# A change to a kernel

A Trainium2 kernel in Tile for eight cores. Each change is traced through the code before it is run; then its result is given, and at the end why.

## The inputs

From the reference program:

~~~python
kernel_name = 'mk_decoder_postln_d1_seqx_r4_2f5556'
~~~

The reference program's inputs, by name, type and shape, before any split over the cores:

~~~text
x: bfloat16 [8, 256, 512]
ctx_1024: bfloat16 [8, 256, 256]
fside_BxSx2_0: bfloat16 [8, 256, 2]
L0_attn_Wq: bfloat16 [2048, 512]
L0_attn_bq: bfloat16 [2048]
L0_attn_Wk: bfloat16 [512, 512]
L0_attn_bk: bfloat16 [512]
L0_attn_Wv: bfloat16 [512, 512]
L0_attn_bv: bfloat16 [512]
L0_attn_Wo: bfloat16 [512, 2048]
L0_xattn_Wq: bfloat16 [512, 512]
L0_xattn_Wkv: bfloat16 [256, 1024]
L0_xattn_Wout: bfloat16 [512, 512]
L0_xattn_bout: bfloat16 [512]
L0_ffn_gate_w: bfloat16 [16, 512]
L0_ffn_expert_bias: bfloat16 [16]
L0_ffn_w_gate: bfloat16 [16, 256, 512]
L0_ffn_w_up: bfloat16 [16, 256, 512]
L0_ffn_w_down: bfloat16 [16, 512, 256]
L0_ffn_sw_gate: bfloat16 [256, 512]
L0_ffn_sw_up: bfloat16 [256, 512]
L0_ffn_sw_down: bfloat16 [512, 256]
~~~

## The kernel

This version passes the check below.

~~~python
import numpy as np
import concourse.bass as bass
from concourse import mybir
from concourse.masks import make_identity
from concourse.replica_groups import get_cc_xor_peer_info
AF = mybir.ActivationFunctionType
ALU = mybir.AluOpType
BF = mybir.dt.bfloat16
F16 = mybir.dt.float16
F32 = mybir.dt.float32
PSUM = bass.MemoryType.PSUM
P = 128
ALL = ("core_a", "core_b", "hbm")
TWO_PI = float(2 * np.pi)
MAGIC = 12582912.0
SAFE = 70.0
def input_shard_spec():
    return {
        "x": (ALL, None, None),
        "ctx_1024": (ALL, None, None),
        "fside_BxSx2_0": (ALL, None, None),
    }
def _consts():
    p = np.arange(P)
    j = p % 16
    t = np.zeros((P, 16), np.float32)
    t[:, 0] = 10000.0 ** (-((j % 8) // 2) / 4.0)
    t[:, 1] = np.where(p % 2 == 0, -1.0, 1.0)
    t[:, 2] = ((p // 16) % 2 == 0).astype(np.float32)
    t[:, 3] = ((p // 16) % 2 == 1).astype(np.float32)
    t[:, 4] = -0.5
    t[p, 8 + p // 16] = 1.0
    return t
def _onehot():
    t = np.zeros((16, 16, P), np.float16)
    for e in range(16):
        t[e, e, :] = 1.0
    return t.reshape(16, 16 * P)
def kernel(tc, ins, outs):
    nc = tc.nc
    te, ve, se, ge, sp = nc.tensor, nc.vector, nc.scalar, nc.gpsimd, nc.sync
    ET = mybir.EngineType
    with (
        tc.tile_pool(name="w", bufs=1) as w,
        tc.tile_pool(name="wk2", bufs=2) as wk2,
        tc.tile_pool(name="wk3", bufs=3) as wk3,
        tc.tile_pool(name="hp", bufs=8) as hp,
        tc.tile_pool(name="hq", bufs=4) as hq,
        tc.tile_pool(name="ew", bufs=11) as ewp,
        tc.tile_pool(name="t2", bufs=11) as t2p,
        tc.tile_pool(name="b8", bufs=3) as b8p,
        tc.tile_pool(name="ps", bufs=2, space=PSUM) as ps,
    ):
        def ew(shape):
            return ewp.tile(shape, BF, name="ew", tag="ew")
        def t2(shape, dt):
            return t2p.tile(shape, dt, name="t2", tag="t2")
        def b8(shape, dt):
            return b8p.tile(shape, dt, name="b8", tag="b8")
        def psA(shape, dt=F32):
            return ps.tile(shape, dt, name="A", tag="A", bufs=2)
        def psB(shape, dt=F32):
            return ps.tile(shape, dt, name="B", tag="B", bufs=4)
        pos = w.tile([P, 2, 2], BF, name="pos")
        se.dma_start(out=pos[:], in_=ins["fside_BxSx2_0"][0].rearrange("(t p) a -> p t a", p=P))
        cst = w.tile([P, 16], F32, name="cst")
        se.dma_start(out=cst[:], in_=nc.inline_tensor(_consts(), name="cst_tab")[:, :])
        xT = t2([P, 4, 256], BF)
        sp.dma_start_transpose(out=xT[:], in_=ins["x"][0])
        brow = w.tile([1, 1536], BF, name="brow")
        se.dma_start(out=brow[:, 0:512], in_=ins["L0_attn_bk"][:].unsqueeze(0))
        se.dma_start(out=brow[:, 512:1024], in_=ins["L0_attn_bv"][:].unsqueeze(0))
        se.dma_start(out=brow[:, 1024:1536], in_=ins["L0_xattn_bout"][:].unsqueeze(0))
        bqn = w.tile([16, 128], BF, name="bqn")
        se.dma_start(out=bqn[:], in_=ins["L0_attn_bq"][:].rearrange("(h d) -> h d", h=16))
        wkvT = ew([P, 2, 4, 512])
        sp.dma_start_transpose(out=wkvT[:, 0], in_=ins["L0_attn_Wk"][:, :])
        sp.dma_start_transpose(out=wkvT[:, 1], in_=ins["L0_attn_Wv"][:, :])
        wqT = [ew([P, 2, 4, 512]) for i in range(2)]
        for i in range(4):
            sp.dma_start_transpose(out=wqT[i // 2][:, i % 2], in_=ins["L0_attn_Wq"][i * 512:(i + 1) * 512, :])
        woT = [ew([P, 8, 512]) for i in range(2)]
        for i in range(4):
            sp.dma_start_transpose(out=woT[i // 2][:, (i % 2) * 4:(i % 2) * 4 + 4, :], in_=ins["L0_attn_Wo"][:, i * 512:(i + 1) * 512])
        ctxT = w.tile([P, 2, 256], BF, name="ctxT")
        sp.dma_start_transpose(out=ctxT[:], in_=ins["ctx_1024"][0])
        wx = ew([P, 4096])
        wkv = wx[:, 0:2048].rearrange("p (a f) -> p a f", a=2)
        sp.dma_start(out=wkv, in_=ins["L0_xattn_Wkv"][:, :].rearrange("(a p) f -> p a f", p=P))
        xwq = wx[:, 2048:4096].rearrange("p (a f) -> p a f", a=4)
        sp.dma_start(out=xwq, in_=ins["L0_xattn_Wq"][:, :].rearrange("(a p) f -> p a f", p=P))
        wy = ew([P, 4096])
        wout = wy[:, 0:2048].rearrange("p (a f) -> p a f", a=4)
        sp.dma_start(out=wout, in_=ins["L0_xattn_Wout"][:, :].rearrange("(a p) f -> p a f", p=P))
        xwS = wy[:, 2048:4096].rearrange("p (a f) -> p a f", a=4)
        gwT = w.tile([P, 4, 16], BF, name="gwT")
        sp.dma_start_transpose(out=gwT[:], in_=ins["L0_ffn_gate_w"][:, :])
        ebias = w.tile([P, 16], BF, name="ebias")
        sp.dma_start(out=ebias[:], in_=ins["L0_ffn_expert_bias"][:].unsqueeze(0).to_broadcast([P, 16]))
        oh = w.tile([16, 16, P], F16, name="oh")
        sp.dma_start(out=oh[:].rearrange("p a b -> p (a b)"), in_=nc.inline_tensor(_onehot(), name="oh_tab")[:, :])
        swg = w.tile([P, 4, 256], BF, name="swg")
        swu = w.tile([P, 4, 256], BF, name="swu")
        swd = w.tile([P, 2, 512], BF, name="swd")
        sp.dma_start_transpose(out=swg[:], in_=ins["L0_ffn_sw_gate"][:, :])
        sp.dma_start_transpose(out=swu[:], in_=ins["L0_ffn_sw_up"][:, :])
        sp.dma_start_transpose(out=swd[:], in_=ins["L0_ffn_sw_down"][:, :])
        wz = w.tile([P, 512], BF, name="wz")
        ve.memset(wz[:], 0.0)
        idb = w.tile([P, P], BF, name="idb")
        make_identity(nc, idb[:])
        idh = w.tile([P, P], F16, name="idh")
        ge.tensor_copy(idh[:], idb[:])
        ones = w.tile([1, 256], BF, name="ones")
        ve.memset(ones[:], 1.0)
        on128 = w.tile([P, P], BF, name="on128")
        ve.memset(on128[:], 1.0)
        va = w.tile([P, 2, 4, 129], F16, name="va")
        ge.memset(va[:, :, :, 128:129], 1.0)
        vx = w.tile([P, 2, 32, 17], F16, name="vx")
        ge.memset(vx[:, :, :, 16:17], 1.0)
        def ln_stats(src):
            st = wk3.tile([P, 6], F32, name="st")
            ve.bn_stats(st[:], src)
            mv = wk3.tile([P, 2], F32, name="mv")
            ve.bn_aggr(mv[:], st[:])
            rs = wk3.tile([P, 1], F32, name="rs")
            ve.tensor_scalar(rs[:], mv[:, 1:2], 1e-5, None, op0=ALU.add)
            ge.tensor_tensor(rs[:], rs[:], cst[:, 4:5], op=ALU.pow)
            return mv, rs
        def ln_hilo(src, hi, lo, act=False):
            mv, rs = ln_stats(src)
            xf = wk2.tile([P, 512], F32, name="xf", tag="xf")
            if act:
                nm = wk3.tile([P, 1], F32, name="nm")
                ve.scalar_tensor_tensor(nm[:], mv[:, 0:1], -1.0, rs[:], op0=ALU.mult, op1=ALU.mult)
                ve.tensor_scalar(hi, src, mv[:, 0:1], rs[:], op0=ALU.subtract, op1=ALU.mult)
                se.activation(xf[:], src, AF.Identity, scale=rs[:], bias=nm[:])
            else:
                ve.tensor_scalar(hi, src, mv[:, 0:1], rs[:], op0=ALU.subtract, op1=ALU.mult)
                ve.tensor_scalar(xf[:], src, mv[:, 0:1], rs[:], op0=ALU.subtract, op1=ALU.mult)
            ge.tensor_tensor(lo, xf[:], hi, op=ALU.subtract)
        def transpose_to(dst, src, t, pool=None):
            tp = (pool or psB)([P, 4, P], F16)
            for k in range(4):
                te.transpose(tp[:, k, :], src[:, t, k * P:(k + 1) * P], idh[:])
            ve.tensor_copy(dst[:, :, t * P:(t + 1) * P], tp[:])
        region = tc.manual_schedule(engines={ET.PE, ET.Activation, ET.DVE, ET.Pool})
        region.__enter__()
        warm = psB([P, 512])
        for i in range(9):
            te.matmul(warm[:], lhsT=wz[:, 0:P], rhs=wz[:], start=True, stop=True)
        prep = w.tile([P, 2, 8, 2, 8], BF, name="prep")
        for t in range(2):
            for a in range(2):
                ge.tensor_copy(prep[:, t, :, a, :], pos[:, t, a:a + 1].unsqueeze(2).to_broadcast([P, 8, 8]))
        pp = psB([P, 2, P], BF)
        for t in range(2):
            te.transpose(pp[:, t, :], prep[:, t].rearrange("p a b c -> p (a b c)"), idb[:])
        ang = t2([P, 2, 256], F32)
        ve.tensor_scalar(ang[:, 0, :], pp[:].rearrange("p a b -> p (a b)"), cst[:, 0:1], float(np.pi / 2), op0=ALU.mult, op1=ALU.add)
        ve.tensor_scalar(ang[:, 1, :], pp[:].rearrange("p a b -> p (a b)"), cst[:, 0:1], None, op0=ALU.mult)
        nrev = t2([P, 2, 256], F32)
        ve.tensor_scalar(nrev[:], ang[:], 1.0 / TWO_PI, MAGIC, op0=ALU.mult, op1=ALU.add)
        ve.tensor_scalar(nrev[:], nrev[:], -MAGIC, None, op0=ALU.add)
        ve.scalar_tensor_tensor(ang[:], nrev[:], -TWO_PI, ang[:], op0=ALU.mult, op1=ALU.add)
        lim = float(np.float32(3.1415925))
        ve.tensor_scalar(ang[:], ang[:], lim, -lim, op0=ALU.min, op1=ALU.max)
        CS = w.tile([P, 2, 256], F32, name="CS")
        se.activation(CS[:], ang[:], AF.Sin)
        ge.tensor_scalar(CS[:, 1, :], CS[:, 1, :], cst[:, 1:2], 0.0, op0=ALU.mult, op1=ALU.add)
        bqp = psB([P, 16], BF)
        te.transpose(bqp[:], bqn[:], idb[0:16, 0:16])
        nbq = w.tile([P, 16], F32, name="nbq")
        bq1 = w.tile([P, 16], F32, name="bq1")
        ve.tensor_scalar(nbq[:], bqp[:], -1.0, None, op0=ALU.mult)
        ve.tensor_scalar(bq1[:], bqp[:], 1.0, None, op0=ALU.add)
        sk = t2([P, 2, 512], BF)
        for t in range(2):
            kp = psB([P, 512])
            te.matmul(kp[:], lhsT=ones[:, 0:128], rhs=brow[:, 0:512], start=True, stop=False)
            for k in range(4):
                te.matmul(kp[:], lhsT=xT[:, k, t * P:(t + 1) * P], rhs=wkvT[:, 0, k, :], start=False, stop=k == 3)
            m_ = hq.tile([P, 512], BF, name="hq", tag="hq")
            se.activation(m_[:], kp[:], AF.Relu, scale=-1.0)
            e_ = hq.tile([P, 512], BF, name="hq", tag="hq")
            se.activation(e_[:], m_[:], AF.Exp, scale=-1.0)
            ve.scalar_tensor_tensor(sk[:, t, :], kp[:], 1.0, e_[:], op0=ALU.add, op1=ALU.max)
        for t in range(2):
            vp = psB([P, 512])
            te.matmul(vp[:], lhsT=ones[:, 0:128], rhs=brow[:, 512:1024], start=True, stop=False)
            for k in range(4):
                te.matmul(vp[:], lhsT=xT[:, k, t * P:(t + 1) * P], rhs=wkvT[:, 1, k, :], start=False, stop=k == 3)
            ve.tensor_copy(va[:, t, :, 0:128], vp[:].rearrange("p (g e) -> p g e", g=4))
        sq = b8([P, 16, 256], BF)
        aT = b8([P, 16, 256], F16)
        kv = w.tile([P, 4, 129], BF, name="kv")
        ats = {}
        qst = {}
        def q_mm(i):
            qp = psA([P, 4, 256])
            e_ = wk2.tile([P, 4, 256], BF, name="qe")
            m_ = wk2.tile([P, 4, 256], BF, name="qm")
            for f in range(4):
                for k in range(4):
                    te.matmul(qp[:, f, :], lhsT=wqT[i // 2][:, i % 2, k, f * P:(f + 1) * P], rhs=xT[:, k, :], start=k == 0, stop=k == 3)
            for f in range(4):
                h = i * 4 + f
                se.activation(m_[:, f, :], qp[:, f, :], AF.Relu, scale=-1.0, bias=nbq[:, h:h + 1])
            for f in (0, 2):
                se.activation(e_[:, f:f + 2, :], m_[:, f:f + 2, :], AF.Exp, scale=-1.0)
            qst[i] = (qp, e_)
        def q_fin(i):
            qp, e_ = qst[i]
            for f in range(4):
                h = i * 4 + f
                ve.scalar_tensor_tensor(sq[:, h, :], qp[:, f, :], bq1[:, h:h + 1], e_[:, f, :], op0=ALU.add, op1=ALU.max)
        def kv_all():
            for g in range(4):
                kvp = psB([P, 129])
                for t in range(2):
                    te.matmul(kvp[:], lhsT=sk[:, t, g * P:(g + 1) * P], rhs=va[:, t, g, :], start=t == 0, stop=t == 1)
                ve.tensor_copy(kv[:, g, :], kvp[:])
        def attn_mm(i):
            np_ = psB([P, 2, 4])
            for t in range(2):
                for j in range(4):
                    te.matmul(np_[:, t, j:j + 1], lhsT=sq[:, 4 * i + j, t * P:(t + 1) * P], rhs=kv[:, i, 128:129], start=True, stop=True)
            rec = wk2.tile([P, 2, 4, 1], F32, name="rec")
            ve.tensor_scalar(rec[:, :, :, 0], np_[:], 1e-6, None, op0=ALU.add)
            ve.reciprocal(rec[:], rec[:])
            for t in range(2):
                ap_ = psB([P, 4, P])
                for j in range(4):
                    te.matmul(ap_[:, j, :], lhsT=sq[:, 4 * i + j, t * P:(t + 1) * P], rhs=kv[:, i, 0:128], start=True, stop=True)
                at = hp.tile([P, 4, P], F16, name="h", tag="h")
                ve.tensor_tensor(at[:], ap_[:], rec[:, t].to_broadcast([P, 4, P]), op=ALU.mult)
                ats[i, t] = at
        def attn_tr(i):
            for t in range(2):
                tp = psB([P, 4, P], F16)
                for j in range(4):
                    te.transpose(tp[:, j, :], ats[i, t][:, j, :], idh[:])
                dst = aT[:, 4 * i:4 * i + 4, t * P:(t + 1) * P]
                if t == 0:
                    ve.tensor_copy(dst, tp[:])
                else:
                    se.copy(dst, tp[:])
        wkS = t2([P, 2, 512], BF)
        def swap(dst, src):
            v0 = src.rearrange("p a (f two) -> p a f two", two=2)
            v1 = dst.rearrange("p a (f two) -> p a f two", two=2)
            ge.tensor_copy(v1[:, :, :, 0], v0[:, :, :, 1])
            ge.tensor_copy(v1[:, :, :, 1], v0[:, :, :, 0])
        kM = [w.tile([P, 4, 256], F16, name=f"kM{o}") for o in range(2)]
        kr = t2([P, 4, 256], F16)
        def ctx_k(c):
            rp = psB([P, 2, 256])
            for s, l_ in enumerate((wkv, wkS)):
                for k in range(2):
                    te.matmul(rp[:, s, :], lhsT=l_[:, k, c * P:(c + 1) * P], rhs=ctxT[:, k, :], start=k == 0, stop=k == 1)
            t12 = wk3.tile([P, 2, 256], F16, name="t12")
            ve.tensor_tensor(t12[:], rp[:], CS[:], op=ALU.mult)
            ve.tensor_tensor(kr[:, c, :], t12[:, 0, :], t12[:, 1, :], op=ALU.add)
        kb = w.tile([P, 4, 8], F16, name="kb")
        def k_mask():
            for o in range(2):
                ve.tensor_scalar(kM[o][:], kr[:], cst[:, 2 + o:3 + o], None, op0=ALU.mult)
        def k_bound():
            kmx = w.tile([P, 4], F32, name="kmx")
            ve.tensor_reduce(kmx[:], kr[:], axis=mybir.AxisListType.X, op=ALU.max, apply_absolute_value=True)
            ve.tensor_tensor(kb[:], cst[:, 8:16].unsqueeze(1).to_broadcast([P, 4, 8]), kmx[:].unsqueeze(2).to_broadcast([P, 4, 8]), op=ALU.mult)
        def ctx_v(t):
            vp = psB([P, 512])
            for k in range(2):
                te.matmul(vp[:], lhsT=ctxT[:, k, t * P:(t + 1) * P], rhs=wkv[:, k, 512:1024], start=k == 0, stop=k == 1)
            se.copy(vx[:, t, :, 0:16], vp[:].rearrange("p (h d) -> p h d", d=16))
        wo_ps = {}
        def wo(t, i):
            if i == 0:
                wo_ps[t] = psB([P, 512])
                for k in range(4):
                    te.matmul(wo_ps[t][:, k * P:(k + 1) * P], lhsT=xT[:, k, t * P:(t + 1) * P], rhs=idb[:], start=k == 0, stop=False)
            for h in range(4 * i, 4 * i + 4):
                te.matmul(wo_ps[t][:], lhsT=aT[:, h, t * P:(t + 1) * P], rhs=woT[h // 8][:, h % 8, :], start=False, stop=h == 15)
        x1h = t2([P, 2, 512], F16)
        x1l = t2([P, 2, 512], F16)
        x1T = t2([P, 4, 256], F16)
        q_mm(0)
        kv_all()
        q_fin(0)
        q_mm(1)
        attn_mm(0)
        q_fin(1)
        q_mm(2)
        attn_tr(0)
        q_mm(3)
        attn_mm(1)
        q_fin(2)
        wo(0, 0)
        attn_tr(1)
        attn_mm(2)
        swap(wkS[:], wkv[:, :, 0:512])
        swap(xwS, xwq)
        q_fin(3)
        wo(0, 1)
        ctx_v(0)
        attn_tr(2)
        ctx_v(1)
        attn_mm(3)
        wo(0, 2)
        ctx_k(0)
        attn_tr(3)
        ctx_k(1)
        ctx_k(2)
        ctx_k(3)
        k_mask()
        k_bound()
        wo(0, 3)
        ln_hilo(wo_ps[0][:], x1h[:, 0, :], x1l[:, 0, :], act=True)
        wo(1, 0)
        wo(1, 1)
        wo(1, 2)
        transpose_to(x1T, x1h, 0, psA)
        eg, eu, ed = {}, {}, {}
        def load_experts(k):
            g_, u_, d_ = ew([P, 4, 1024]), ew([P, 4, 1024]), ew([P, 2, 2048])
            sp.dma_start_transpose(out=g_[:], in_=ins["L0_ffn_w_gate"][4 * k:4 * k + 4].rearrange("e i h -> (e i) h"))
            sp.dma_start_transpose(out=u_[:], in_=ins["L0_ffn_w_up"][4 * k:4 * k + 4].rearrange("e i h -> (e i) h"))
            sp.dma_start_transpose(out=d_[:], in_=ins["L0_ffn_w_down"][4 * k:4 * k + 4].rearrange("e h i -> (e h) i"))
            eg[k], eu[k], ed[k] = g_, u_, d_
        for k in range(4):
            load_experts(k)
        qr = t2([P, 4, 256], F16)
        ob = t2([P, 2, 512], F16)
        oT = t2([P, 4, 256], F16)
        def qproj(t, cc, pool=None):
            ts = slice(t * P, (t + 1) * P)
            rp = (pool or psB)([P, 2, 2, P])
            for c2 in range(2):
                c = cc * 2 + c2
                for s, l_ in enumerate((xwq, xwS)):
                    for k in range(4):
                        te.matmul(rp[:, c2, s, :], lhsT=l_[:, k, c * P:(c + 1) * P], rhs=x1T[:, k, ts], start=k == 0, stop=k == 3)
            t12 = wk3.tile([P, 2, 2, P], F16, name="t12")
            ve.tensor_tensor(t12[:], rp[:], CS[:, :, ts].unsqueeze(1).to_broadcast([P, 2, 2, P]), op=ALU.mult)
            ve.tensor_tensor(qr[:, cc * 2:cc * 2 + 2, ts], t12[:, :, 0, :], t12[:, :, 1, :], op=ALU.add)
        gsc = w.tile([P, 2], F32, name="gsc")
        gfl = w.tile([P, 2], F32, name="gfl")
        gi = w.tile([P, 1], mybir.dt.int32, name="gi")
        gps = {}
        def guard_bound(t):
            ts = slice(t * P, (t + 1) * P)
            aq = wk3.tile([P, 4, P], F16, name="aq", tag="t12")
            if t == 0:
                se.activation(aq[:], qr[:, :, ts], AF.Abs)
            else:
                ve.scalar_tensor_tensor(aq[:], qr[:, :, ts], -1.0, qr[:, :, ts], op0=ALU.mult, op1=ALU.max)
            gp_ = psB([P, 33])
            for c in range(4):
                te.matmul(gp_[:, c * 8:c * 8 + 8], lhsT=aq[:, c, :], rhs=kb[:, c, :], start=True, stop=True)
            bm = wk3.tile([P, 1], F32, name="bm")
            ve.reduce_max(bm[:], gp_[:, 0:32], axis=mybir.AxisListType.X)
            vi = wk3.tile([P, 1], BF, name="vi")
            ve.tensor_scalar(vi[:], bm[:], 4.0 * SAFE, None, op0=ALU.is_gt)
            gps[t] = (gp_, vi)
        def guard_count(t):
            gp_, vi = gps[t]
            te.matmul(gp_[:, 32:33], lhsT=on128[:], rhs=vi[:], start=True, stop=True)
            ve.tensor_scalar(gsc[:, t:t + 1], gp_[:, 32:33], 0.5, 0.25, op0=ALU.is_lt, op1=ALU.mult)
            ve.tensor_scalar(gfl[:, t:t + 1], gp_[:, 32:33], 0.5, None, op0=ALU.is_gt)
            if t == 1:
                ve.tensor_tensor(gi[:], gfl[:, 0:1], gfl[:, 1:2], op=ALU.add)
        O = {}
        PTs = {}
        def logits(t, c, rr, warmers):
            ts = slice(t * P, (t + 1) * P)
            L = psA([P, 2, 2, 2, P])
            for i in range(warmers):
                te.matmul(L[:, 0].rearrange("p a b c -> p (a b c)"), lhsT=wz[:, 0:P], rhs=wz[:], start=True, stop=True)
            for o in range(2):
                for kt in range(2):
                    for r2 in range(2):
                        r = rr * 2 + r2
                        te.matmul(L[:, r2, o, kt, :], lhsT=kM[o][32 * r:32 * r + 32, c, kt * P:(kt + 1) * P],
                                  rhs=qr[32 * r:32 * r + 32, c, ts], start=True, stop=True)
            PT = wk3.tile([P, 2, 2, 2, P], BF, name="PT")
            se.activation(PT[:], L[:], AF.Exp, scale=gsc[:, t:t + 1])
            PTs[t, c, rr] = PT
        def pv(t, c, rr):
            if c % 2 == 0 and rr == 0:
                O[t, c // 2] = psB([P, 16, 17])
            O_, PT = O[t, c // 2], PTs[t, c, rr]
            for r2 in range(2):
                for o in range(2):
                    head = c * 8 + (rr * 2 + r2) * 2 + o
                    for kt in range(2):
                        te.matmul(O_[:, head % 16, :], lhsT=PT[:, r2, o, kt, :], rhs=vx[:, kt, head, :], start=kt == 0, stop=kt == 1)
        def norm_o(t, half):
            O_ = O[t, half]
            rc = wk2.tile([P, 16, 1], F32, name="rc")
            ve.reciprocal(rc[:], O_[:, :, 16:17])
            ve.tensor_tensor(ob[:, t, half * 256:(half + 1) * 256].rearrange("p (h d) -> p h d", d=16), O_[:, :, 0:16],
                             rc[:].to_broadcast([P, 16, 16]), op=ALU.mult)
        def trans_o(t, half):
            tp = psB([P, 2, P], F16)
            for j in range(2):
                te.transpose(tp[:, j, :], ob[:, t, half * 256 + j * P:half * 256 + (j + 1) * P], idh[:])
            ve.tensor_copy(oT[:, half * 2:half * 2 + 2, t * P:(t + 1) * P], tp[:])
        x2h = t2([P, 2, 512], F16)
        x2l = t2([P, 2, 512], F16)
        x2T = t2([P, 4, 256], F16)
        x2lT = t2([P, 4, 256], F16)
        cbT = w.tile([16, 256], F16, name="cbT")
        ebf = w.tile([P, 16], F32, name="ebf")
        ge.tensor_copy(ebf[:], ebias[:])
        def post(t, act=False):
            op_ = psB([P, 512])
            te.matmul(op_[:], lhsT=ones[:, 0:128], rhs=brow[:, 1024:1536], start=True, stop=False)
            te.matmul(op_[:], lhsT=idh[:], rhs=x1h[:, t, :], start=False, stop=False)
            te.matmul(op_[:], lhsT=idh[:], rhs=x1l[:, t, :], start=False, stop=False)
            for k in range(4):
                te.matmul(op_[:], lhsT=oT[:, k, t * P:(t + 1) * P], rhs=wout[:, k, :], start=False, stop=k == 3)
            ln_hilo(op_[:], x2h[:, t, :], x2l[:, t, :], act)
        cbs = {}
        def router(t):
            ts = slice(t * P, (t + 1) * P)
            lg = psB([P, 16])
            for s, src in enumerate((x2T, x2lT)):
                for k in range(4):
                    te.matmul(lg[:], lhsT=src[:, k, ts], rhs=gwT[:, k, :], start=s == 0 and k == 0, stop=s == 1 and k == 3)
            sc = wk2.tile([P, 16], F32, name="sc")
            ve.tensor_scalar(sc[:], lg[:], -87.0, None, op0=ALU.max)
            se.activation(sc[:], sc[:], AF.Exp, scale=-1.0)
            ve.tensor_scalar(sc[:], sc[:], 1.0, None, op0=ALU.add)
            ve.reciprocal(sc[:], sc[:])
            sbb = wk2.tile([P, 16], F32, name="sbb")
            ve.tensor_tensor(sbb[:], sc[:], ebf[:], op=ALU.add)
            mx = wk2.tile([P, 8], F32, name="mx")
            ve.max(mx[:], sbb[:])
            mk = wk2.tile([P, 16], F32, name="mk")
            ve.tensor_scalar(mk[:], sbb[:], mx[:, 3:4], None, op0=ALU.is_ge)
            ve.tensor_tensor(mk[:], mk[:], sc[:], op=ALU.mult)
            sm = wk2.tile([P, 1], F32, name="sm")
            ve.reduce_sum(sm[:], mk[:], axis=mybir.AxisListType.X)
            ve.reciprocal(sm[:], sm[:])
            cb = wk2.tile([P, 16], F16, name="cb")
            ve.tensor_scalar(cb[:], mk[:], sm[:], None, op0=ALU.mult)
            cbs[t] = cb
        def comb_tr(t):
            cp = psB([16, P], F16)
            te.transpose(cp[:], cbs[t][:], idh[:])
            ve.tensor_copy(cbT[:, t * P:(t + 1) * P], cp[:])
        def expert(e):
            if e < 0:
                return swg, swu, swd, 0, 0
            return eg[e // 4], eu[e // 4], ed[e // 4], (e % 4) * 256, (e % 4) * 512
        FILL = tuple(range(-1, 7))
        gub = {}
        def gate_up_t(gu, e, t):
            wg, wu, _, off, _ = expert(e)
            for s, w_ in enumerate((wg, wu)):
                for i in range(2):
                    for k in range(4):
                        te.matmul(gu[:, s, i, :], lhsT=w_[:, k, off + i * P:off + (i + 1) * P], rhs=x2T[:, k, t * P:(t + 1) * P], start=k == 0, stop=k == 3)
        def fill(e, evac, fresh=True):
            gu = psB([P, 2, 2, P])
            gate_up_t(gu, e, 0)
            j = (e + 1) // 2
            if fresh and e % 2 == 1:
                tg = "qe" if j % 2 == 0 else "qm"
                gub[j] = wk2.tile([P, 2, 2, 2, P], F16, name=tg, tag=tg)
            evac(gub[j][:, (e + 1) % 2], gu[:])
        def exact_xattn(t):
            ts = slice(t * P, (t + 1) * P)
            for c in range(4):
                for r in range(4):
                    L = psA([P, 2, 256])
                    for o in range(2):
                        te.matmul(L[:, o, :], lhsT=qr[32 * r:32 * r + 32, c, ts], rhs=kM[o][32 * r:32 * r + 32, c, :], start=True, stop=True)
                    nm = wk3.tile([P, 2], F32, name="emax")
                    ve.reduce_max(nm[:], L[:], axis=mybir.AxisListType.X)
                    ve.tensor_scalar(nm[:], nm[:], -0.25, None, op0=ALU.mult)
                    Pq = wk3.tile([P, 2, 256], BF, name="PT", tag="PT")
                    for o in range(2):
                        se.activation(Pq[:, o, :], L[:, o, :], AF.Exp, scale=0.25, bias=nm[:, o:o + 1])
                    tp = psB([P, 2, 2, P], BF)
                    for o in range(2):
                        for kt in range(2):
                            te.transpose(tp[:, o, kt, :], Pq[:, o, kt * P:(kt + 1) * P], idb[:])
                    PT = wk3.tile([P, 2, 2, P], BF, name="PT", tag="PT")
                    ve.tensor_copy(PT[:], tp[:])
                    head = c * 8 + r * 2
                    O_ = psB([P, 2, 17])
                    for o in range(2):
                        for kt in range(2):
                            te.matmul(O_[:, o, :], lhsT=PT[:, o, kt, :], rhs=vx[:, kt, head + o, :], start=kt == 0, stop=kt == 1)
                    rc = wk2.tile([P, 2, 1], F32, name="rc2")
                    ve.reciprocal(rc[:], O_[:, :, 16:17])
                    ve.tensor_tensor(ob[:, t, head * 16:head * 16 + 32].rearrange("p (h d) -> p h d", d=16), O_[:, :, 0:16],
                                     rc[:].to_broadcast([P, 2, 16]), op=ALU.mult)
        steps = [(t, c, rr) for t in range(2) for c in range(4) for rr in range(2)]
        qproj(0, 0, psA)
        qproj(0, 1, psA)
        wo(1, 3)
        guard_bound(0)
        guard_count(0)
        ln_hilo(wo_ps[1][:], x1h[:, 1, :], x1l[:, 1, :])
        hooks = {
            3: [lambda: transpose_to(x1T, x1h, 1)],
            4: [lambda: qproj(1, 0), lambda: norm_o(0, 0)],
            5: [lambda: qproj(1, 1), lambda: trans_o(0, 0)],
            6: [lambda: guard_bound(1)],
            7: [lambda: guard_count(1)],
            8: [lambda: norm_o(0, 1)],
            9: [lambda: trans_o(0, 1)],
            10: [lambda: post(0)],
            12: [lambda: norm_o(1, 0)],
            14: [lambda: transpose_to(x2T, x2h, 0), lambda: trans_o(1, 0)],
            15: [lambda: fill(-1, ve.tensor_copy)],
        }
        warmers = {2: 1, 3: 1, 6: 1, 7: 1, 8: 1, 9: 1, 11: 1, 12: 1, 13: 1, 14: 1}
        for i, s_ in enumerate(steps):
            logits(*s_, warmers.get(i, 0))
            if i:
                pv(*steps[i - 1])
            for f in hooks.get(i, []):
                f()
        fill(0, ve.tensor_copy)
        pv(*steps[15])
        norm_o(1, 1)
        transpose_to(x2lT, x2l, 0)
        fill(1, se.copy)
        trans_o(1, 1)
        router(0)
        fill(2, se.copy)
        post(1, act=True)
        fill(3, se.copy)
        fill(4, se.copy)
        comb_tr(0)
        fill(5, se.copy)
        fill(6, se.copy)
        transpose_to(x2T, x2h, 1)
        transpose_to(x2lT, x2l, 1)
        unsafe = nc.values_load(gi[0:1, 0:1], min_val=0, max_val=2)
        with tc.If(unsafe > 0):
            for t in range(2):
                exact_xattn(t)
                trans_o(t, 0)
                trans_o(t, 1)
                post(t)
                transpose_to(x2T, x2h, t)
                transpose_to(x2lT, x2l, t)
            router(0)
            comb_tr(0)
            for e in FILL:
                fill(e, ve.tensor_copy, fresh=False)
        cw = b8([P, 16, 256], F16)
        y = [psB([P, 512]) for _ in range(2)]
        for t in range(2):
            te.matmul(y[t][:], lhsT=idh[:], rhs=x2h[:, t, :], start=True, stop=False)
        def pair_mm(j, between=None):
            gu = psA([P, 2, 2, 2, P])
            for d in range(2):
                gate_up_t(gu[:, d], 2 * j - 1 + d, 1)
                if d == 0 and between:
                    between()
            return gu
        def pair_hidden(j, gu):
            h_ = hq.tile([P, 2, 2, 256], BF, name="hq", tag="hq")
            s_ = wk2.tile([P, 2, 2, 256], BF, name="xf", tag="xf")
            for t, src in ((0, gub[j]), (1, gu)):
                ts = slice(t * P, (t + 1) * P)
                se.activation(s_[:, :, :, ts], src[:, :, 0], AF.Silu)
                ve.tensor_tensor(h_[:, :, :, ts], src[:, :, 1], s_[:, :, :, ts], op=ALU.mult)
            return h_
        def pair_scale(j, h_):
            d = 1 if j == 0 else 0
            ve.tensor_tensor(h_[:, d:2], h_[:, d:2], cw[:, 2 * j - 1 + d:2 * j + 1, :].unsqueeze(2).to_broadcast([P, 2 - d, 2, 256]), op=ALU.mult)
        def hidden(e):
            wg, wu, _, off, _ = expert(e)
            h_ = hp.tile([P, 2, 256], BF, name="h", tag="h")
            s_ = wk3.tile([P, 2, 256], BF, name="sil")
            gu = psA([P, 2, 2, 256])
            for s, w_ in enumerate((wg, wu)):
                for i in range(2):
                    for k in range(4):
                        te.matmul(gu[:, s, i, :], lhsT=w_[:, k, off + i * P:off + (i + 1) * P], rhs=x2T[:, k, :], start=k == 0, stop=k == 3)
            se.activation(s_[:], gu[:, 0], AF.Silu)
            ve.tensor_tensor(h_[:], gu[:, 1], s_[:], op=ALU.mult)
            if e >= 0:
                ve.tensor_tensor(h_[:], h_[:], cw[:, e:e + 1, :].to_broadcast([P, 2, 256]), op=ALU.mult)
            return h_
        def down(h_, e, t):
            _, _, wd, _, off = expert(e)
            for i in range(2):
                te.matmul(y[t][:], lhsT=h_[:, i, t * P:(t + 1) * P], rhs=wd[:, i, off:off + 512], start=False, stop=e == 15 and i == 1)
        def cw_pair(e):
            cwp = psB([P, 2, 256])
            for j in range(2):
                te.matmul(cwp[:, j, :], lhsT=oh[:, e + j, :], rhs=cbT[:], start=True, stop=True)
            se.copy(cw[:, e:e + 2, :], cwp[:])
        LATE = 10
        every = [b8([P, 8, 512], BF) for _ in range(2)]
        for t in range(2):
            ge.memset(every[t][:], 0.0)
        gp = pair_mm(0, lambda: router(1))
        gp1 = pair_mm(1)
        hps = {0: pair_hidden(0, gp)}
        comb_tr(1)
        cw_pair(0)
        hps[1] = pair_hidden(1, gp1)
        cw_pair(2)
        pair_scale(0, hps[0])
        gp = pair_mm(2)
        pair_scale(1, hps[1])
        gp1 = pair_mm(3)
        hps[2] = pair_hidden(2, gp)
        cw_pair(4)
        cw_pair(6)
        pend = []
        prev = None
        for e in range(7, 16):
            if e % 2 == 0 and e >= 8:
                cw_pair(e)
            h_ = hidden(e)
            if e == 7:
                pair_scale(2, hps[2])
                hps[3] = pair_hidden(3, gp1)
                pair_scale(3, hps[3])
                for j in range(4):
                    for d in range(2):
                        for t in range(2):
                            down(hps[j][:, d], 2 * j - 1 + d, t)
            if prev is not None:
                down(prev[0], prev[1], 0)
                if prev[1] >= LATE:
                    pend.append(prev)
                else:
                    down(prev[0], prev[1], 1)
            prev = (h_, e)
        down(prev[0], prev[1], 0)
        for a in pend:
            down(a[0], a[1], 1)
        down(prev[0], prev[1], 1)
        def final(t):
            mv, rs = ln_stats(y[t][:])
            yo = w.tile([P, 512], BF, name=f"yo{t}")
            ve.tensor_scalar(yo[:], y[t][:], mv[:, 0:1], rs[:], op0=ALU.subtract, op1=ALU.mult)
            return yo
        with tc.collective(replica_groups=[list(range(8))], shared_outs=[e_[:] for e_ in every], sems=2) as cc:
            for t in range(2):
                yo = final(t)
                recv = cc.sems[t]
                for arm in tc.SwitchCoreId([ET.Pool], n=128):
                    rank = arm.logical % 8
                    if rank == 0:
                        cc.wait_entry_barrier(synchronizes=[every[t][:]])
                        total = sum(bin(get_cc_xor_peer_info(arm.logical + r, r).peer_dma_mask).count("1") for r in range(1, 8))
                        cc.wait_inc(recv, total, acquire=[every[t][:]])
                    else:
                        peer = get_cc_xor_peer_info(arm.logical, rank)
                        cc.remote_dma(every[t][:, rank, :], yo[:], remote_sem=recv, pid=peer.peer_pid,
                                      routing_id=peer.peer_routing_id, dma_engine_mask=peer.peer_dma_mask)
                ts = slice(t * P, (t + 1) * P)
                sp.dma_start(out=outs[0][0, ts, :], in_=yo[:])
                sp.dma_start(out=outs[0][1:8, ts, :].rearrange("r p f -> p r f"), in_=every[t][:, 1:8, :])
        region.__exit__(None, None, None)
~~~

## The check

Each version is built for the chip and then run in the instruction-level simulator with its race detector on. The run must end, and the outputs must be finite and agree with the reference within bounds. A version can fail by a data race, a semaphore race, a deadlock, NaN or inf, wrong values, a read of memory that it has not written, or a refusal by the build. The simulator fills memory that was never written with NaN and refuses most reads of bytes that still belong to an earlier tile. Tile gives a tile its slot at its first write; tiles of one tag take their slots in the order in which the code first writes them, while other ready work may be reordered; a deadlock over slots is found when the kernel is built. The race detector takes semaphore waits and drains, with what follows from them, as order. Queue order serves between TensorE's matmuls and transposes, except in the row-tile case below; on another engine it does not order a compute instruction's write after an earlier compute instruction's read, whatever the distance. It also counts as data races, when nothing orders them, two engines on one PSUM bank and 32-partition quadrant, reads included; two matmuls from different row tiles of one tiling mode into one bank and quadrant; and two Pool instructions in which different Q7 cores both read or both write the same 16 partitions, the cores being counted from each operand's start partition. A wait on an engine's compute instruction covers its earlier compute instructions. Most reads of SBUF or PSUM bytes last written under another tensor's name are refused, padding included.

## Change 1, to the kernel above

~~~diff
--- before.py
+++ after.py
@@ -315,13 +315,14 @@
         ctx_k(2)
         ctx_k(3)
         k_mask()
-        k_bound()
         wo(0, 3)
         ln_hilo(wo_ps[0][:], x1h[:, 0, :], x1l[:, 0, :], act=True)
         wo(1, 0)
         wo(1, 1)
         wo(1, 2)
         transpose_to(x1T, x1h, 0, psA)
+        wo(1, 3)
+        k_bound()
         eg, eu, ed = {}, {}, {}
         def load_experts(k):
             g_, u_, d_ = ew([P, 4, 1024]), ew([P, 4, 1024]), ew([P, 2, 2048])
@@ -376,8 +377,9 @@
         def logits(t, c, rr, warmers):
             ts = slice(t * P, (t + 1) * P)
             L = psA([P, 2, 2, 2, P])
-            for i in range(warmers):
-                te.matmul(L[:, 0].rearrange("p a b c -> p (a b c)"), lhsT=wz[:, 0:P], rhs=wz[:], start=True, stop=True)
+            if warmers:
+                for n in (512, 128):
+                    te.matmul(L[:, 0].rearrange("p a b c -> p (a b c)")[:, 0:n], lhsT=wz[:, 0:P], rhs=wz[:, 0:n], start=True, stop=True)
             for o in range(2):
                 for kt in range(2):
                     for r2 in range(2):
@@ -456,28 +458,35 @@
                 return swg, swu, swd, 0, 0
             return eg[e // 4], eu[e // 4], ed[e // 4], (e % 4) * 256, (e % 4) * 512
         FILL = tuple(range(-1, 7))
-        gub = {}
         def gate_up_t(gu, e, t):
             wg, wu, _, off, _ = expert(e)
             for s, w_ in enumerate((wg, wu)):
                 for i in range(2):
                     for k in range(4):
                         te.matmul(gu[:, s, i, :], lhsT=w_[:, k, off + i * P:off + (i + 1) * P], rhs=x2T[:, k, t * P:(t + 1) * P], start=k == 0, stop=k == 3)
-        def fill(e, evac, fresh=True):
+        def fill(e, evac):
             gu = psB([P, 2, 2, P])
             gate_up_t(gu, e, 0)
-            j = (e + 1) // 2
-            if fresh and e % 2 == 1:
-                tg = "qe" if j % 2 == 0 else "qm"
-                gub[j] = wk2.tile([P, 2, 2, 2, P], F16, name=tg, tag=tg)
-            evac(gub[j][:, (e + 1) % 2], gu[:])
+            evac(gub[:, e + 1], gu[:])
+        def refill(group, first, count):
+            with tc.For_i(0, count) as i:
+                gu = psB([P, 2, 2, P])
+                for s, w_ in enumerate((eg[group], eu[group])):
+                    for h in range(2):
+                        for k in range(4):
+                            te.matmul(gu[:, s, h, :], lhsT=w_[:, k, bass.ds(i * 256 + h * P, P)], rhs=x2T[:, k, 0:P], start=k == 0, stop=k == 3)
+                ve.tensor_copy(gub[:, bass.ds(i + first + 1, 1)].rearrange("p o a b c -> p (o a) b c"), gu[:])
         def exact_xattn(t):
             ts = slice(t * P, (t + 1) * P)
-            for c in range(4):
+            with tc.For_i(0, 4) as c:
+                qm = wk2.tile([P, 8, P], F16, name="qm", tag="qm")
+                ve.tensor_tensor(qm[:], qr[:, bass.ds(c, 1), ts].to_broadcast([P, 8, P]), cst[:, 8:16].unsqueeze(2).to_broadcast([P, 8, P]), op=ALU.mult)
+                kc = wk2.tile([P, 256], F16, name="qe", tag="qe")
+                ve.tensor_tensor(kc[:].unsqueeze(1), kM[0][:, bass.ds(c, 1), :], kM[1][:, bass.ds(c, 1), :], op=ALU.add)
                 for r in range(4):
                     L = psA([P, 2, 256])
                     for o in range(2):
-                        te.matmul(L[:, o, :], lhsT=qr[32 * r:32 * r + 32, c, ts], rhs=kM[o][32 * r:32 * r + 32, c, :], start=True, stop=True)
+                        te.matmul(L[:, o, :], lhsT=qm[:, r * 2 + o, :], rhs=kc[:], start=True, stop=True)
                     nm = wk3.tile([P, 2], F32, name="emax")
                     ve.reduce_max(nm[:], L[:], axis=mybir.AxisListType.X)
                     ve.tensor_scalar(nm[:], nm[:], -0.25, None, op0=ALU.mult)
@@ -490,22 +499,22 @@
                             te.transpose(tp[:, o, kt, :], Pq[:, o, kt * P:(kt + 1) * P], idb[:])
                     PT = wk3.tile([P, 2, 2, P], BF, name="PT", tag="PT")
                     ve.tensor_copy(PT[:], tp[:])
-                    head = c * 8 + r * 2
                     O_ = psB([P, 2, 17])
                     for o in range(2):
                         for kt in range(2):
-                            te.matmul(O_[:, o, :], lhsT=PT[:, o, kt, :], rhs=vx[:, kt, head + o, :], start=kt == 0, stop=kt == 1)
+                            te.matmul(O_[:, o, :], lhsT=PT[:, o, kt, :], rhs=vx[:, kt, bass.ds(c * 8 + (r * 2 + o), 1), :].rearrange("p o d -> p (o d)"),
+                                      start=kt == 0, stop=kt == 1)
                     rc = wk2.tile([P, 2, 1], F32, name="rc2")
                     ve.reciprocal(rc[:], O_[:, :, 16:17])
-                    ve.tensor_tensor(ob[:, t, head * 16:head * 16 + 32].rearrange("p (h d) -> p h d", d=16), O_[:, :, 0:16],
+                    ve.tensor_tensor(ob[:, t, bass.ds(c * 128 + r * 32, 32)].rearrange("p (h d) -> p h d", d=16), O_[:, :, 0:16],
                                      rc[:].to_broadcast([P, 2, 16]), op=ALU.mult)
         steps = [(t, c, rr) for t in range(2) for c in range(4) for rr in range(2)]
         qproj(0, 0, psA)
         qproj(0, 1, psA)
-        wo(1, 3)
         guard_bound(0)
         guard_count(0)
         ln_hilo(wo_ps[1][:], x1h[:, 1, :], x1l[:, 1, :])
+        gub = b8([P, 8, 2, 2, P], F16)
         hooks = {
             3: [lambda: transpose_to(x1T, x1h, 1)],
             4: [lambda: qproj(1, 0), lambda: norm_o(0, 0)],
@@ -526,6 +535,7 @@
                 pv(*steps[i - 1])
             for f in hooks.get(i, []):
                 f()
+        unsafe = nc.values_load(gi[0:1, 0:1], min_val=0, max_val=2)
         fill(0, ve.tensor_copy)
         pv(*steps[15])
         norm_o(1, 1)
@@ -542,7 +552,6 @@
         fill(6, se.copy)
         transpose_to(x2T, x2h, 1)
         transpose_to(x2lT, x2l, 1)
-        unsafe = nc.values_load(gi[0:1, 0:1], min_val=0, max_val=2)
         with tc.If(unsafe > 0):
             for t in range(2):
                 exact_xattn(t)
@@ -553,8 +562,9 @@
                 transpose_to(x2lT, x2l, t)
             router(0)
             comb_tr(0)
-            for e in FILL:
-                fill(e, ve.tensor_copy, fresh=False)
+            fill(-1, ve.tensor_copy)
+            refill(0, 0, 4)
+            refill(1, 4, 3)
         cw = b8([P, 16, 256], F16)
         y = [psB([P, 512]) for _ in range(2)]
         for t in range(2):
@@ -569,7 +579,7 @@
         def pair_hidden(j, gu):
             h_ = hq.tile([P, 2, 2, 256], BF, name="hq", tag="hq")
             s_ = wk2.tile([P, 2, 2, 256], BF, name="xf", tag="xf")
-            for t, src in ((0, gub[j]), (1, gu)):
+            for t, src in ((0, gub[:, 2 * j:2 * j + 2]), (1, gu)):
                 ts = slice(t * P, (t + 1) * P)
                 se.activation(s_[:, :, :, ts], src[:, :, 0], AF.Silu)
                 ve.tensor_tensor(h_[:, :, :, ts], src[:, :, 1], s_[:, :, :, ts], op=ALU.mult)
~~~

### Trace

1. The hunks, in order.
   - `k_bound()` moves later and `wo(1, 3)` moves ahead of it: `kr`, `kb`, `wo_ps[1]`.
   - Warmers become two matmuls, n = 512 and 128, into `L[:, 0]` (tag A).
   - `gub` changes from four `wk2` tiles (tags qe/qm) to one tile; `fill` writes `gub[:, e + 1]`; `refill` is a new runtime loop.
   - `exact_xattn` loops at run time over `c`, with new tiles `qm` and `kc` on tags qm/qe and dynamic slices of `qr`, `kM`, `vx`, `ob`.
   - `gub = b8([P, 8, 2, 2, P], F16)`: a new tile on tag b8, a pool of `bufs=3`.
   - `values_load` moves ahead of `fill(0, ...)`.
   - The guarded branch calls `fill(-1)`, `refill(0, 0, 4)`, `refill(1, 4, 3)`.
   - `pair_hidden` reads `gub[:, 2 * j:2 * j + 2]`.

2. `k_bound` and `wo(1, 3)`. `kb` is written from `kr` and first read by `guard_bound(0)`, which still follows. `kr` (tag t2, 11 slots) stays live a little longer. First writes on t2 run xT, ang, nrev, sk, wkS, kr, x1h, x1l, x1T, qr, ob, then oT; `ang` and `nrev` die before `q_mm(0)`, so oT finds a slot. `wo(1, 3)` reads `aT` for h = 12..15, filled by `attn_tr(3)`, and `woT[1]`, all earlier. This closes.

3. Warmers. `L[:, 0]` is 2·2·128 = 512 fp32, one bank. Columns 0:128 are rewritten with `start=True`, and the logits matmuls then overwrite on the same engine. The Trainium skill's PSUM page says a `first_mm` matmul clears the bits and overwrites, and nothing here needs the warm sums. No fault.

4. `exact_xattn`. Does the one-hot form select the right heads? `t[p, 8 + p // 16] = 1.0`, so `qm[:, r * 2 + o, :]` keeps partitions 32r+16o to 32r+16o+15, the rows that `kM[o]` kept in row group r. `kc` is `kM[0] + kM[1]`, the whole of `kr`. The K = 128 product equals the old one. Head index c·8+r·2+o is at most 24+7 = 31, inside `vx`'s 32; the `ob` offset is at most 384+96 = 480, with 32 columns ending at 512. Shapes `[P, 1, P]` to `[P, 8, P]` and `[P, 1, 256]` agree. Tag sizes: `qm` 8·128·2 = 2048 B and the old qe/qm 4·256·2 = 2048 B, so no growth. DVE writes both tiles before PE reads them.

5. `refill`. Group 0, i = 0..3: columns i·256 + h·128, at most 768+128+128 = 1024, and index i+1 = 1..4. Group 1, i = 0..2: index i+5 = 5..7. With `fill(-1)` at index 0, all eight rows are covered. `gu` is `[P, 2, 2, P]`, one bank, and the rearranged destination has the same shape. This closes.

6. `values_load` reads `gi`, written by `guard_count(1)` in hook 7, before step 15 ends. The source is written and the move is harmless.

7. Tag b8. Sizes: `sq` 16·256·2 = 8192 B; `gub` 8·512·2 = 8192 B; `cw` 8192 B; each `every` 8·512·2 = 8192 B. No slot grows, so space is unchanged. The number of live tiles is the question: there are three slots and now six tiles.

   First writes in code order: `sq` (`q_fin(0)`), `aT` (`attn_tr(0)`), `gub` (hook 15, `fill(-1, ve.tensor_copy)`), `every[0]` and `every[1]` (`ge.memset(every[t][:], 0.0)`), then `cw` (`se.copy(cw[:, e:e + 2, :], cwp[:])` in `cw_pair(0)`). The call `cw = b8(...)` comes earlier but takes no slot.

8. Slots by hand. `sq` takes slot 0, `aT` slot 1 and `gub` slot 2. `sq` is last read in `attn_mm(3)` and `aT` in `wo(1, 3)`, so `every[0]` takes slot 0 and `every[1]` slot 1. Both are held to the end of the kernel: remote writes arrive in them and the last DMA reads `every[t][:, 1:8, :]`. Only slot 2 is left for `cw`, so it must wait for the last read of `gub`.

   Before the change the order was `sq`, `aT`, `every[0]` (slot 2), `every[1]` (sq's slot), `cw` (aT's slot): three live tiles at the end, which fits.

9. Who reads `gub` last? `pair_hidden(3, gp1)`, inside the loop at e == 7, reads `gub[:, 6:8]` through `se.activation(... AF.Silu)` and a DVE multiply. It stands after `cw_pair(0)`, `cw_pair(2)`, `cw_pair(4)` and `cw_pair(6)`, all ACT copies into `cw`. Even `pair_hidden(1, gp1)` stands after `cw_pair(0)`.

   Can ACT run these Silus ahead of the copy? The whole stretch lies inside `tc.manual_schedule(engines={ET.PE, ET.Activation, ET.DVE, ET.Pool})`, so ACT and DVE keep the written order, which the placement of the hooks relies on. ACT then stops at the first copy into `cw`, waiting for slot 2; slot 2 is released only after Silus queued behind that copy. On DVE, `pair_scale(0, hps[0])` reads `cw` and stands ahead of the multiplies of `pair_hidden(2)` and `pair_hidden(3)`, closing a second loop.

   Could the memsets go after `cw` instead? Tiles of one tag are first written in code order, so no. `cw` cannot take a slot from `every`, which lives to the end.

10. `pair_hidden`'s slice: `gub[:, 2j:2j+2]` is `[P, 2, 2, 2, P]`, as the old tile was, and j = 3 covers 6..7. Values would be right if this point were reached.

11. Weighing. The other new operands, indices and moved reads hold up. The b8 tag needs four live tiles (`gub`, `every[0]`, `every[1]`, `cw`) in three slots, and `cw`'s first write must precede the reads that release `gub`. That circular wait does not depend on data or timing and would be met while the schedule is built. The remaining doubt is how strictly the manual region holds ACT to code order. A deadlock over slots is the forecast.

Verdict before the run: it deadlocks (chance of passing: 8 in 100).

### Result

The version deadlocked.

~~~text
concourse.bass_interp.DeadlockException: Deadlock detected!
Tile b8_1844 (needed by I-1957, InstTensorCopy from kernel.py::612) is waiting for a slot of tag 'b8' (without tag= or offset=, a tile's tag is its name) of pool 'b8' (bufs=3); all of that tag's slots are held by b8_1849, b8_1850, b8_765.
Tile A_2003 (needed by I-2004, InstMatmult from kernel.py::466) is waiting for a slot of tag 'A' (without tag= or offset=, a tile's tag is its name) of pool 'ps' (bufs=2); all of that tag's slots are held by A_1912, A_1969.
If the tiles on a line above must be live at the same time, raise bufs= for their tag or give some of them another tag.
Core 0, ins I-1960, InstActivation from kernel.py::584 deadlocked waiting for instruction I-1957, InstTensorCopy from kernel.py::612 to start in instruction I-1960
Core 0, ins I-1961, InstTensorTensor from kernel.py::585 deadlocked waiting for instruction I-1960, InstActivation from kernel.py::584 to complete in instruction I-1961
Core 0, ins I-1962, InstActivation from kernel.py::584 deadlocked waiting for instruction I-1960, InstActivation from kernel.py::584 to start in instruction I-1962
Core 0, ins I-1963, InstTensorTensor from kernel.py::585 deadlocked waiting for instruction I-1962, InstActivation from kernel.py::584 to complete in instruction I-1963
Core 0, ins I-1963, InstTensorTensor from kernel.py::585 deadlocked waiting for instruction I-1961, InstTensorTensor from kernel.py::585 to start in instruction I-1963
Core 0, ins I-1967, InstTensorCopy from kernel.py::612 deadlocked waiting for instruction I-1962, InstActivation from kernel.py::584 to start in instruction I-1967
Core 0, ins I-1968, InstTensorTensor from kernel.py::589 deadlocked waiting for instruction I-1957, InstTensorCopy from kernel.py::612 to complete in instruction I-1968
Core 0, ins I-1968, InstTensorTensor from kernel.py::589 deadlocked waiting for instruction I-1963, InstTensorTensor from kernel.py::585 to start in instruction I-1968
[cut]
~~~

## Trying a fix

Steps 7 to 9 hold this fault: b8_1844 is `cw`, needed by I-1957; b8_1849 and b8_1850 are `every`, b8_765 is `gub`; I-1960 is a Silu behind that copy. `cw` must be written before `every`, whose second tile can await `gub`'s last read. `bufs=4` would lack SBUF space.

~~~diff
--- before.py
+++ after.py
@@ -613,6 +613,4 @@
         LATE = 10
         every = [b8([P, 8, 512], BF) for _ in range(2)]
-        for t in range(2):
-            ge.memset(every[t][:], 0.0)
         gp = pair_mm(0, lambda: router(1))
         gp1 = pair_mm(1)
@@ -620,4 +618,6 @@
         comb_tr(1)
         cw_pair(0)
+        for t in range(2):
+            ge.memset(every[t][:], 0.0)
         hps[1] = pair_hidden(1, gp1)
         cw_pair(2)
~~~

With `cw` first written before `every`, `cw` and `every[0]` take the slots of `sq` and `aT`, and `every[1]` waits for `gub`. Only Pool waits there, and Pool has no work that `pair_hidden(3)` needs, so no circle remains. The b8 space total is unchanged. The main risk is a fault that the deadlock hid, in the runtime loops, their dynamic slices or the guarded branch; none shows in the code. Chance of passing: 84 in 100.

The patched version passed the check.

The run confirms that the deadlock is gone and that no hidden fault stopped the check; the patched version was not run on a chip. The patch cures the fault and gives up only the early start of the `every` memsets. "`cw` must be written before `every`" is too strong: before `every[1]` is enough. No run tested `bufs=4`.

## Why change 1 failed

The deciding rule is that a tile gets its slot at its first write, in code order within its tag, so a first write must not wait for reads that themselves wait for it, whether they are queued behind it on its own engine or, as on DVE here, behind an instruction that needs its data. The slot rule comes from the check's text and the engine order from the manual region. Before the change `gub` lived in `wk2`, so that `b8` had three tiles live at the end for its three slots.

On a chip. The build stops while the instructions are being ordered, so no program exists and nothing reaches a chip.

The trace in hindsight. The forecast was right, by the right cause; steps 7 to 9 decided it. Step 11 overstates one thing: it says that the tag needs four live tiles. That holds only for this order of first writes, since the patched version passes with three slots by letting `every[1]` wait until `gub` is dead. Step 9's "Could the memsets go after `cw` instead?" is answered with no because first writes follow code order; that bars a reordering by the scheduler, not moving the lines, which is what the patch does.

Recounted: `sq`, `gub`, `cw` and each `every` are 8192 B; `qm` is 2048 B; the last `ob` offset is 480; `refill` covers rows 1 to 7.

The doubt left in step 11, how strictly the manual region holds ACT to code order, is settled by the message, in which a Silu waits for the copy ahead of it to start. The patched version leaves the other hunks alone and so supports their closures, though nothing printed shows whether the guarded branch of steps 4 and 5 ran.

To carry over. When a new tile joins a tag of fixed `bufs` in a `tc.manual_schedule` region that holds its engines to code order, list that tag's first writes in code order with each tile's last read, and check that no tile's first write waits for reads that come behind it, for instance in the queue of its own engine or on another engine behind an instruction that needs what it writes. The position of the `tile()` call does not count.
